# A change to a kernel

A Trainium2 kernel in raw Bass. Each change is traced through the code before it is run; then its result is given, and at the end why.

## The kernel

This version passes the check below. Parts that the changes do not touch are left out, as marked.

~~~python
from contextlib import ExitStack
import numpy as np
import concourse.bass as bass
from concourse import mybir
F32, BF16, I32 = mybir.dt.float32, mybir.dt.bfloat16, mybir.dt.int32
ACT = mybir.ActivationFunctionType
ALU = mybir.AluOpType
AX = mybir.AxisListType
P = 128
B, S, D = 8, 256, 256
NT = B * S // P
H, DH = 16, 16
HU = 8
# ... lines 14 to 42 left out
        if self.reg is None and self.c in SPLIT_AT:
# ... lines 44 to 46 left out
def wait(e, sem, value):
    if not isinstance(value, int):
        e.wait_ge(sem, value)
        if e.engine in TICKS:
            e.sem_inc(TICKS[e.engine], 1)
    elif value > 0:
        e.wait_ge(sem, value)
LOOP_FROM, LOOPS = 3, 2
GROUPS = ((0, 2), (2, 4), (4, 8), (8, 12), (12, 16))
# ... lines 56 to 70 left out
def attention(nc, top, a, K):
    x_sb, ctx_sb, gates, identf = K["x"], K["ctx"], K["gates"], K["identf"]
    rows_ln, route = K["ln_b"], K["route"]
    x, ctx_in, g_x, g_f = a["x"], a["ctx_1024"], a["g_xattn"], a["g_ffn"]
    with ExitStack() as ctx:
        sb = lambda n, s, d: ctx.enter_context(nc.sbuf_tensor("a_" + n, s, d))
        ps = lambda n, s, d: ctx.enter_context(nc.psum_tensor(n, s, d))
        sem = top
# ... lines 79 to 89 left out
        nm = sb("nm", [P, 2, HU, 2], F32)
# ... lines 91 to 95 left out
        rz = sb("rz", [P, 2, 4], F32)
# ... lines 97 to 101 left out
        M = ps("M", [P, 512], F32)
# ... lines 103 to 107 left out
        s_st, s_rs, s_dv, s_mr = sem("s_st"), sem("s_rs"), sem("s_dv"), sem("s_mr")
# ... lines 109 to 115 left out
        s_xw, s_zr, s_nm = sem("s_xw"), sem("s_zr"), sem("s_nm")
        lin = K["lin"]
# ... lines 118 to 120 left out
        logits = M[:, 0:NT * E0].rearrange("p (t e) -> p t e", e=E0)
        route.place_banks(xT_turned, logits)
        def sync(e):
            def load(dst, src, i, s):
                t0, t1 = GROUPS[i]
# ... lines 126 to 189 left out
        def pool(e):
# ... lines 191 to 242 left out
            def step(n):
# ... lines 244 to 278 left out
                if n.valid():
                    r = n.mod(4)
                    wait(e, s_pv, (n - 4).times(2, 3))
                    e.tensor_copy(v32[:, r, :, :, 0:DH],
                                  ctx_sb[:, bass.ds(n.tile(), 2), P * n.mod(2):P * n.mod(2) + P].rearrange(
# ... lines 284 to 305 left out
        def scalar(e):
            def normalise(n):
                wait(e, s_tt, (n - 2).times(1, 1))
                for c in range(2):
                    t = n.tile() + c
                    e.activation(qn[:, n.mod(2), c:c + 1, :], x_sb[:, bass.ds(t, 1), P * n.mod(2):P * n.mod(2) + P],
                                 ACT.Identity, bias=nmr[:, bass.ds(t, 1)], scale=rstd[:, bass.ds(t, 1)]).then_inc(s_qn, 1)
# ... lines 313 to 403 left out
        def vector(e):
# ... lines 405 to 408 left out
            def statistics(g):
                t0, t1 = GROUPS[g]
# ... lines 411 to 424 left out
            def ones(r):
# ... lines 426 to 428 left out
            def norm(m, g):
# ... lines 430 to 439 left out
                c0 = P * m.mod(2) + 4 * DH * g
# ... lines 441 to 528 left out
        def tensor(e):
# ... lines 530 to 545 left out
            def pass1(n, h):
# ... lines 547 to 550 left out
                for c in range(2):
                    dst = S1[h % 2]
# ... lines 553 to 640 left out
class Chain:
    def __init__(self, e, sem, count=0):
        self.e, self.sem, self.count = e, sem, count
    def __call__(self, ins):
        ins.then_inc(self.sem, 1)
        self.count += 1
        self.e.wait_ge(self.sem, self.count)
# ... lines 648 to 650 left out
E1 = 8
# ... lines 652 to 665 left out
    def __init__(self, sem, name, x_sb, tmp, eps=1e-5):
        self.stats, self.mv, self.vare, self.mhalf, self.rstd, self.nmr = tmp
        self.x, self.eps = x_sb, eps
        self.s_st, self.s_mv, self.s_var, self.s_rs, self.s_nm = (
            sem(name + n) for n in ("_stats", "_mv", "_var", "_rstd", "_nmr"))
# ... lines 671 to 690 left out
class Router:
    def __init__(self, sb, K):
        self.K = K
# ... lines 694 to 701 left out
        self.xT = flat[:, 1, :].rearrange("p (u a b t) -> p u a b t", a=2, b=2, t=P)
    def place_banks(self, T, logits):
        self.T, self.logits = T, logits
# ... lines 705 to 708 left out
    def normalise(self, e, first, end):
        e.wait_ge(self.norm.s_nm, 1 + max(g for g, (t0, _) in enumerate(NORM_GROUPS) if t0 <= first))
        for t in range(first, end):
            e.tensor_scalar(self.xn[:, t, :], self.K["x"][:, t, :], self.norm.rstd[:, t:t + 1], self.norm.nmr[:, t:t + 1],
                            ALU.mult, ALU.add).then_inc(self.s_ln, 1)
    def normalise_scalar(self, e, first, end):
        e.wait_ge(self.norm.s_nm, 1 + max(g for g, (t0, _) in enumerate(NORM_GROUPS) if t0 <= first))
        for t in range(first, end):
            e.activation(self.xn[:, t, :], self.K["x"][:, t, :], ACT.Identity, bias=self.norm.nmr[:, t:t + 1],
                         scale=self.norm.rstd[:, t:t + 1]).then_inc(self.s_la, 1)
# ... lines 719 to 752 left out
    c(e.tensor_reduce(mx, lg, axis=AX.X, op=ALU.max))
# ... lines 754 to 757 left out
def keep_clock(e, bank, K, n):
    for _ in range(n):
        e.matmul(bank, K["onesb"][:], K["onesb"][:, 0:1].to_broadcast([P, bank.shape[1]]), start=True, stop=True)
# ... lines 761 to 769 left out
    def __init__(self, sync, tensor, scalar, vector, pool, stored, gates=None, late=None):
        self.sync, self.tensor, self.scalar, self.vector, self.pool = sync, tensor, scalar, vector, pool
        self.stored, self.gates, self.late = stored, gates, late
def tile_banks(nc, ctx, pre):
    ps = lambda n, s: ctx.enter_context(nc.psum_tensor(pre + n, s, F32))
    HP, T = [ps(f"HP{i}", [P, NJ, P]) for i in range(2)], [ps(f"T{i}", [P, 512]) for i in range(2)]
    return HP, [ps(f"Y{i}", [P, 512]) for i in (1, 0)][::-1], T
def expert_tiles(nc, sem, pre, K, tiles, rows_dram, y_dram, table, func, cols, load, load_small, side, head, banks):
    w1, w2, s_w1, s_w2, ready = K["w1"], K["w2"], K["s_w1"], K["s_w2"], K["w_ready"]
    WR = len(s_w1)
    GR, YR = 8, 4
    AHEAD = GR - 2
    with ExitStack() as ctx:
        sb = lambda n, s, d: ctx.enter_context(nc.sbuf_tensor(pre + n, s, d))
# ... lines 784 to 789 left out
        HP, Y, T = banks
        states = [t[:] for t in T] + [HP[i // 2][:, i % 2 * 4:i % 2 * 4 + 4, :].rearrange("p a b -> p (a b)") for i in range(4)]
        turned, product = [t[:, 0:D] for t in T], [HP[1][:, 4 * i:4 * i + 4, :].rearrange("p a b -> p (a b)") for i in range(2)]
        s_rw = [sem(f"{pre}rw{i}") for i in range(GR)]
# ... lines 794 to 799 left out
        with nc.Block(no_gpsimd_drain=True) as block:
            @block.sync
            def _(e):
# ... lines 803 to 817 left out
                e.wait_ge(s_rw[1], 16)
                head.late(e)
                for n in range(tiles):
                    weights(n + (WR - 1), False)
# ... lines 822 to 827 stand in the diff
                side.load_rows(e)
            @block.tensor
            def _(e):
                def turn_rows(n):
                    wait(e, s_rw[n % GR], landed(n, GR))
                    wait(e, s_te, n - 1)
                    for k in range(2):
                        i = e.transpose(T[n % 2][:, P * k:P * k + P], rows[:, n % GR, P * k:P * k + P], K["identf"][:])
# ... lines 836 to 858 left out
                side.tensor_head(e, turned, product, Y[1][:, 0:D])
                turn_rows(0)
                for n in range(tiles + 1):
                    if n < tiles:
                        up(n)
                    if n == 0:
                        side.tensor_free(e, NT)
                    if n + 1 < tiles:
                        turn_rows(n + 1)
                    if n == 2:
# ... lines 869 to 875 stand in the diff
            def _(e):
                head.scalar(e)
                side.scalar_head(e, turned, product)
                for n in range(tiles):
# ... lines 880 to 882 left out
                    for j in range(NJ):
                        if j % 4 == 0:
                            wait(e, s_hp, 2 * n + j // 4 + 1)
                        i = e.activation(hT[:, r, j, :], HP[r][:, j, :], func, bias=col[:, n % 4, j:j + 1])
                        if j % 4 == 3:
# ... lines 888 to 893 stand in the diff
                    r = n % 2
                    wait(e, s_t, n + 1)
# ... lines 896 to 904 left out
                side.vector_head(e)
                evac(0)
                side.complete(e, 0)
                for n in range(tiles + 1):
                    if n + 1 < tiles:
                        evac(n + 1)
                    side.vector(e, n, Y[1][:, 0:D])
# ... lines 912 to 917 stand in the diff
                    r = n % GR
                    wait(e, s_t, n - GR + 1)
                    e.indirect_dma_start(rows[:, r], None, rows_dram, bass.IndirectOffsetOnAxis(ap=table[:, n, 0:1], axis=0),
                                         bounds_check=TOK - 1, oob_is_err=False).then_inc(s_rw[r], 16)
# ... lines 922 to 929 left out
                for n in range(tiles + 1):
                    if n + AHEAD < tiles:
                        fetch(n + AHEAD)
# ... lines 933 to 938 stand in the diff
    return n + sum(mixed_tile(m) is not None for m in range(n))
def last_entry(n):
    return entry_of(n) + (mixed_tile(n) is not None)
def top2_tiles(nc, sem, K, table, table2, cols, load, load_small, load_lane, load_lane_small, out, s_gt, head, banks):
# ... lines 943 to 945 left out
    GR, YR = 8, 4
    AHEAD = GR - 2
    with ExitStack() as ctx:
        sb = lambda n, s: ctx.enter_context(nc.sbuf_tensor("e1_" + n, s, F32))
# ... lines 950 to 957 left out
        HP, Y, T = banks
        flatHP = [v[:].rearrange("p j t -> p (j t)") for v in HP]
        s_rw = [sem(f"e1_rw{i}") for i in range(GR)]
# ... lines 961 to 982 left out
        with nc.Block(no_gpsimd_drain=True) as block:
# ... lines 984 to 1139 left out
            def _(e):
# ... lines 1141 to 1159 left out
                def add_biases(n):
# ... lines 1161 to 1164 left out
                    for b in range(2):
                        half = slice(512 * b, 512 * b + 512)
# ... lines 1167 to 1232 left out
    for dst, pattern, base, mul in ((place, [[1, P]], 0, 0), (part, [[0, NT]], 0, 1), (ttile, [[1, NT]], k * NT, 0)):
# ... lines 1234 to 1280 left out
def switch_layer(nc, sem, a, K, before):
    gates, route = K["gates"], K["route"]
    with ExitStack() as ctx:
        sb = lambda n, s, d: ctx.enter_context(nc.sbuf_tensor("b_" + n, s, d))
# ... lines 1285 to 1288 left out
        lin = K["lin"]
        lin.place(ctx, nc)
        with ExitStack() as c2:
            sb2 = lambda n, s, d: c2.enter_context(nc.sbuf_tensor("b_" + n, s, d))
            lg, w, ex = (sb2(n, [P, NT, E0], F32) for n in ("lg", "w", "ex"))
# ... lines 1294 to 1300 left out
            t1 = sb2("t1", [P, 8, NT], F32)
# ... lines 1302 to 1307 left out
            s_cn, s_ex, s_r2, s_io, s_tab, s_oh = (sem("b_" + n) for n in ("cn", "ex", "r2", "io", "tab", "oh"))
# ... lines 1309 to 1425 left out
            def load_small(e, n, col, s_col, b2, s_b2):
                e.dma_start(col, b1T[:, bass.ds(n.times(NJ), NJ)]).then_inc(s_col, 16)
                e.dma_start(b2, a["L0_ffn_b2"][bass.ds(n.times(1), 1), :].to_broadcast([P, D])).then_inc(s_b2, 16)
            expert_tiles(nc, sem, "e0_", K, E0, K["rows"], K["y0"], table, ACT.Relu, NJ, load, load_small, lin,
                         Head(route_sync, route_tensor, route_scalar, route_vector, route_pool, stored, late=late), banks)
def load_w0(e, a, n, second, dst, s):
    if second:
        src = a["L0_ffn_W2"].rearrange("e (j p) d -> p (e j) d", p=P)[:, bass.ds(n.times(NJ), NJ), :]
    else:
        src = a["L0_ffn_W1"].rearrange("e (k p) f -> p (e k) f", p=P)[:, bass.ds(n.times(2), 2), :]
    e.dma_start(dst, src).then_inc(s, 16)
# ... lines 1437 to 1439 left out
class KeysValues:
    def __init__(self, a, sb, sem, K, rows):
# ... lines 1442 to 1451 stand in the diff
        self.s_wkv, self.s_w, self.n_w = sem("c_wkv"), sem("c_w"), 16 * 8
        self.s_y0 = [sem(f"c_y0{i}") for i in range(len(Y0_GROUPS))]
# ... lines 1454 to 1468 left out
    def load_rows(self, e):
        for (t0, t1), s in zip(Y0_GROUPS, self.s_y0):
            e.dma_start(self.y0[:, t0:t1, :], self.K["y0"].rearrange("(t p) d -> p t d", p=P)[:, t0:t1, :]).then_inc(s, 16)
    def load_kv(self, e):
        half = lambda n: self.a["L1_xattn_" + n].rearrange("(k p) n -> p k n", p=P)
        e.dma_start(self.wkv[:, :, 0:D], half("wk")).then_inc(self.s_wkv, 16)
        e.dma_start(self.wkv[:, :, D:2 * D], half("wv")).then_inc(self.s_wkv, 16)
    def load(self, e):
        a, s = self.a, self.s_w
        half = lambda n: a["L1_xattn_" + n].rearrange("(k p) n -> p k n", p=P)
        row = lambda n: a["L1_xattn_" + n].rearrange("(o n) -> o n", o=1)
        e.dma_start(self.wq[:], half("wq")).then_inc(s, 16)
        e.dma_start(self.wd[:], half("dense_w")).then_inc(s, 16)
        e.dma_start(self.gam[:], row("ln_gamma").to_broadcast([P, D])).then_inc(s, 16)
        e.dma_start(self.bet[:], row("ln_beta").to_broadcast([P, D])).then_inc(s, 16)
        e.dma_start(self.db[:], row("dense_b")).then_inc(s, 16)
# ... lines 1485 to 1494 stand in the diff
        c(e.affine_select(out=headm[:], in_=headm[:], compare_op=ALU.is_ge, fill=0.0, base=0,
                          pattern=[[-DH, HU]], channel_multiplier=1))
        c(e.affine_select(out=headm[:], in_=headm[:], compare_op=ALU.is_ge, fill=0.0, base=DH - 1,
                          pattern=[[DH, HU]], channel_multiplier=-1))
        c(e.tensor_copy(mask[:, 0:P].rearrange("p (h d) -> p h d", d=DH),
                        headm[:].unsqueeze(2).to_broadcast([P, HU, DH])))
        c(e.tensor_copy(mask[:, P:HW], headm[:]))
    def state(self, e, b, bank, s):
        for h in range(2):
            for c in range(2):
                t = 2 * b + c
                i = e.matmul(bank[:, 0:P + 1] if h == 0 else bank[:, D:D + P + 1], self.key[:, t, P * h:P * h + P],
                             self.values[:, self.slot(t), (P + 1) * h:(P + 1) * h + P + 1], start=(c == 0), stop=(c == 1))
        i.then_inc(s, 1)
    def block_diagonal(self, e, b, bank, s):
# ... lines 1510 to 1523 left out
        sb = lambda n, s: ctx.enter_context(nc.sbuf_tensor("kv_" + n, s, F32))
        self.st, self.mv, self.rs = sb("st", [P, 2, 2, 6]), sb("mv", [P, 2, 2, 2]), sb("rs", [P, 2, 2])
        self.tk = sb("tk", [P, 2, 2 * D])
        self.ones = sb("ones", [P, P])
# ... lines 1528 to 1532 left out
    def constants(self, e):
        e.memset(self.ones[:], 1.0 / D).then_inc(self.s_kg, 1)
# ... lines 1535 to 1611 left out
        for i, raw in enumerate((self.key[:, t, :], self.value(t))):
# ... lines 1613 to 1616 left out
    def complete(self, e, t):
        r = t % 2
        e.wait_ge(self.s_ks, t + 1)
        e.reciprocal(self.rs[:, r, :], self.rs[:, r, :]).then_inc(self.s_kf, 1)
        wait(e, self.s_kd, t - 1)
        for i, raw in enumerate((self.key[:, t, :], self.value(t))):
            e.scalar_tensor_tensor(self.tk[:, r, D * i:D * i + D], raw, self.mv[:, r, i, 0:1],
                                   self.gam[:], ALU.subtract, ALU.mult).then_inc(self.s_kf, 1)
        for i in range(2):
            e.wait_ge(self.s_kf, 5 * t + 2 + i)
            e.scalar_tensor_tensor(self.tk[:, r, D * i:D * i + D], self.tk[:, r, D * i:D * i + D], self.rs[:, r, i:i + 1],
                                   self.bet[:], ALU.mult, ALU.add).then_inc(self.s_kf, 1)
        e.wait_ge(self.s_kf, 5 * t + 4)
        e.tensor_scalar(self.key[:, t, :], self.tk[:, r, 0:D], 0.0, EPS_K, ALU.max, ALU.add).then_inc(self.s_kz, 1)
# ... lines 1631 to 1642 left out
    def pool(self, e, n):
# ... lines 1644 to 1649 left out
        if n < NT:
            t = n
            em = self.ccol[:, t:t + 1]
# ... lines 1653 to 1659 left out
VW = D + 2
LEAD = 2
# ... lines 1662 to 1679 stand in the diff
        rs = sb("rs", [P, 2, 1])
        qh = sb("qh", [P, 2, D])
        qT, qr = sb("qT", [P, 2, 2, P]), sb("qr", [P, 2, 2, P])
        zr = sb("zr", [P, 2, 2, HU])
# ... lines 1684 to 1709 stand in the diff
        (s_cst, s_gb, s_db, s_kv, s_bd, s_ad, s_tx, s_xe, s_u, s_bn, s_rc, s_ap, s_qt, s_qe, s_rl, s_at, s_z, s_an, s_ot, s_oe,
         s_dd, s_d2, s_r2, s_dn, s_gm, s_x2) = (sem("c_" + n) for n in (
             "cst", "gb", "dbt", "kv", "bd", "ad", "tx", "xe", "u", "bn", "rc", "ap", "qt", "qe", "rl", "at", "z", "an", "ot", "oe",
             "dd", "d2", "r2", "dn", "gm", "x2"))
        LAG = 8
        END = NT + LAG + 4
# ... lines 1716 to 1733 stand in the diff
                    e.dma_start(flat[b, :, P * (t % 2):P * (t % 2) + P, :].rearrange("h n d -> n h d"),
                                att[:, t % 4, :].rearrange("p (h d) -> p h d", d=DH)).then_inc(s_fl[b % 2], 16)
                e.wait_ge(s_fl[b % 2], 32 * (b // 2 + 1))
                for t in (2 * b, 2 * b + 1):
                    wait(e, s_ot, t - 3)
# ... lines 1739 to 1744 stand in the diff
            c = Chain(e, s_cst)
            c(e.memset(eps[:, 0:1], EPS_LN * 1e-5))
            c(e.memset(eps[:, 1:2], EPS_LN))
            c(e.memset(eps[:, 2:3], EPS_Z * EPS_Z))
# ... lines 1749 to 1760 stand in the diff
            def rectified(t):
                r = t % 2
                e.wait_ge(s_qe, t + 1)
                wait(e, s_at, t - 1)
                e.tensor_tensor(qr[:, r], qT[:, r], eps[:, 3:4].unsqueeze(2).to_broadcast([P, 2, P]), ALU.add).then_inc(s_rl, 1)
# ... lines 1766 to 1789 stand in the diff
            def key_values(b):
                wait(e, s_bd, 2 * (b - STATES_EARLY - 1))
                lin.state(e, b, banks[b % 2], s_kv)
            def turn_x(t):
                e.wait_ge(s_ad, t + 1)
                wait(e, s_xe, t)
                for k in range(2):
                    i = e.transpose(TX[:, P * k:P * k + P], x_sb[:, t, P * k:P * k + P], K["identf"][:])
                i.then_inc(s_tx, 1)
            def queries(t):
# ... lines 1800 to 1806 stand in the diff
                wait(e, s_qe, t)
                for h in range(2):
                    i = e.transpose(QT[:, P * h:P * h + P], qh[:, t % 2, P * h:P * h + P], K["identf"][:])
                i.then_inc(s_qt, 1)
# ... lines 1811 to 1864 stand in the diff
                    turn_x(i - 1)
                if 0 <= i - 4 < NT:
                    attend(i - 4)
                if 0 <= i - LAG < NT:
# ... lines 1869 to 1885 stand in the diff
                    if t == t0:
                        e.wait_ge(s, 16)
                e.activation(y0[:, t, :], y0[:, t, :], ACT.Copy, scale=K["gk0"][:, t:t + 1]).then_inc(s_yg, 1)
# ... lines 1889 to 1891 left out
            def move_x(t):
                e.wait_ge(s_tx, t + 1)
                wait(e, s_u, t - 1)
                e.activation(xT[:, t % 2].rearrange("p k t -> p (k t)"), TX[:, 0:D], ACT.Copy).then_inc(s_xe, 1)
# ... lines 1896 to 1902 stand in the diff
                for h in range(2):
                    i = e.activation(qT[:, t % 2, h, :], QT[:, P * h:P * h + P], ACT.Relu,
                                     bias=lin.ccol[:, NT + 2 + h:NT + 3 + h], scale=lin.ccol[:, NT + h:NT + h + 1])
                i.then_inc(s_qe, 1)
            def root(t):
                e.wait_ge(s_vq, t + 1)
                e.activation(rs[:, t % 2], rs[:, t % 2], ACT.Sqrt, bias=eps[:, 0:1]).then_inc(s_sq, 1)
            def root_out(t):
                e.wait_ge(s_d2, 2 * t + 2)
                e.activation(rs2[:, t % 2], mv2[:, t % 2, 1:2], ACT.Sqrt, bias=eps[:, 1:2]).then_inc(s_s2, 1)
            def move_out(t):
                e.wait_ge(s_ot, t + 1)
                wait(e, s_dd, t - 1)
                e.activation(aT[:, t % 2].rearrange("p k t -> p (k t)"), OT[:, 0:D], ACT.Copy).then_inc(s_oe, 1)
# ... lines 1917 to 1930 stand in the diff
                if 0 <= i - LAG - 1 < NT:
                    root_out(i - LAG - 1)
                if 0 <= i - 2 < NT:
                    root(i - 2)
                if 0 <= i - LAG < NT:
                    move_out(i - LAG)
# ... lines 1937 to 1939 left out
                    apply(i - 2)
# ... lines 1941 to 1954 stand in the diff
                lin.block_diagonal(e, b, banks[b % 2], s_bd)
            def add_expert(t):
                e.wait_ge(s_yg, t + 1)
                e.tensor_tensor(x_sb[:, t, :], x_sb[:, t, :], y0[:, t, :], ALU.add).then_inc(s_ad, 1)
            def measure_x(t):
                e.wait_ge(s_ad, t + 1)
                e.bn_stats(st[:, t % 4, 0, :], x_sb[:, t, :]).then_inc(s_bn, 1)
            def measure(t):
                r = t % 2
                e.wait_ge(s_u, t + 1)
                e.bn_stats(st[:, t % 4, 1, :], U[r]).then_inc(s_bn, 1)
# ... lines 1966 to 1971 left out
                wait(e, s_ap, t - 1)
                e.scalar_tensor_tensor(rs[:, r], mvx[:, r, 1:2], EPS_LN, mvu[:, r, 1:2], ALU.mult, ALU.add).then_inc(s_vq, 1)
            def inverse(t):
                e.wait_ge(s_sq, t + 1)
                e.reciprocal(rs[:, t % 2], rs[:, t % 2]).then_inc(s_rc, 1)
            def inverse_out(t):
                e.wait_ge(s_s2, t + 1)
                e.reciprocal(rs2[:, t % 2], rs2[:, t % 2]).then_inc(s_r2, 1)
            def divide(t):
# ... lines 1981 to 1984 left out
                e.tensor_scalar(zr[:, r], AT[:, :, P:HW], EPS_K, None, ALU.add).then_inc(s_z, 1)
# ... lines 1986 to 1988 left out
                e.tensor_tensor(att[:, t % 4, :].rearrange("p (h g d) -> p h g d", h=2, d=DH),
                                AT[:, :, 0:P].rearrange("p h (g d) -> p h g d", d=DH),
                                zr[:, r].unsqueeze(3).to_broadcast([P, 2, HU, DH]), ALU.mult).then_inc(s_an, 1)
            def measure_out(t):
                e.wait_ge(s_dd, t + 1)
                e.bn_stats(st2[:, t % 2, :], DN[t % 2]).then_inc(s_d2, 1)
                e.wait_ge(s_d2, 2 * t + 1)
                e.bn_aggr(mv2[:, t % 2, :], st2[:, t % 2, :]).then_inc(s_d2, 1)
            def measure_z(t):
                e.wait_ge(s_x2, t + 1)
# ... lines 1999 to 2015 stand in the diff
                    add_expert(i)
                if i < NT:
                    measure_x(i)
                if STATES_EARLY <= i < B:
# ... lines 2020 to 2022 left out
                if 0 <= i - LAG - 1 < NT:
# ... lines 2024 to 2041 stand in the diff
    par, lg = K["top"]["par"], K["top"]["lg"]
    with ExitStack() as ctx:
        sb = lambda n, s, d=F32: ctx.enter_context(nc.sbuf_tensor("d_" + n, s, d))
# ... lines 2045 to 2052 left out
        def entry(e, n, k, top):
            return e.value_load(etab[0:1, k, bass.ds(n.times(1), 1)], min_val=0, max_val=top)
        def load(e, n, second, dst, s, free):
# ... lines 2056 to 2061 left out
            e.dma_start(dst, src, **({} if n.reg is None and n.c < 2 else {"cond": new})).then_inc(s, 16)
# ... lines 2063 to 2066 left out
        def load_lane(e, c, l, second, dst, s):
# ... lines 2068 to 2072 left out
            e.dma_start(dst, src, cond=lane_entry(e, c, l, 1, 1)).then_inc(s, 16)
        def load_lane_small(e, c, l, col, s_col, b1, s_b1, b2, s_b2):
            x = lane_entry(e, c, l, 0, E1 - 1)
            e.dma_start(col, par[:, bass.ds(x, 1), NJ:N_COL]).then_inc(s_col, 16)
            e.dma_start(b1, a["L1_ffn_b1"][bass.ds(x, 1), :].to_broadcast([LANE, FF])).then_inc(s_b1, 16)
            e.dma_start(b2, a["L1_ffn_b2"][bass.ds(x, 1), :].to_broadcast([LANE, D])).then_inc(s_b2, 16)
        def load_small(e, n, col, s_col, b2, s_b2):
            x = entry(e, n, 0, E1 - 1)
            e.dma_start(col, par[:, bass.ds(x, 1), :]).then_inc(s_col, 16)
# ... lines 2082 to 2093 left out
        with ExitStack() as c2:
            sb2 = lambda n, s, d=F32: c2.enter_context(nc.sbuf_tensor("d_" + n, s, d))
# ... lines 2096 to 2100 left out
            t1 = sb2("t1", [P, 12, NT])
# ... lines 2102 to 2127 left out
            s_cn, s_ex, s_r2, s_io = (sem("d_" + n) for n in ("cn", "ex", "r2", "io"))
# ... lines 2129 to 2299 left out
def program(nc, a, out):
    with ExitStack() as ctx:
        sb = lambda n, s, d: ctx.enter_context(nc.sbuf_tensor(n, s, d))
        sem = lambda n: ctx.enter_context(nc.semaphore(n))
        K = {"x": sb("x_sb", [P, NT + 2, D], F32), "ctx": sb("ctx_sb", [P, NT + 2, D], F32),
             "gates": sb("gates", [P, 8], F32)}
        for q in (mybir.EngineType.Pool, mybir.EngineType.SP):
            TICKS[q] = ctx.enter_context(nc.semaphore(f"tick_{len(TICKS)}"))
        K["identf"] = sb("identf", [P, P], F32)
        K["onesf"] = sb("onesf", [1, P], F32)
        K["onesb"] = sb("onesb", [P, P], BF16)
# ... lines 2311 to 2324 left out
        K["lin"] = KeysValues(a, sb, sem, K, rows)
        K["route"] = Router(sb, K)
        K["z"] = rows
        K["top"] = {"par": sb("top_par", [P, E1, N_COL], F32), "lg": sb("top_lg", [P, NT, E1], F32)}
        K["s_kept"] = sem("s_kept")
        with expert_weights(nc, sem, "w0_", K, 4):
            K["w_ready"] = 4
            K["lin"].stage()
            with Phase(nc) as phase:
# ... lines 2334 to 2336 left out
                states = ExitStack()
# ... lines 2338 to 2357 left out
~~~

## The check

Each version is built for the chip and then run in the instruction-level simulator with its race detector on. The run must end, and the outputs must be finite and agree with the reference within bounds. A version can fail by a data race, a semaphore race, a deadlock, NaN or inf, wrong values, a read of memory that it has not written, or a refusal by the build. The simulator fills memory that was never written with NaN and refuses most reads of bytes that still belong to an earlier tile.

## Change 1, to the kernel above

~~~diff
--- before.py
+++ after.py
@@ -822,6 +822,7 @@
                     weights(n + (WR - 2), True)
                     if n + 2 < tiles:
                         small(n + 2)
+                    side.load_router(e, n - 4)
                 e.wait_ge(s_h, 2 * tiles)
                 for r in range(YR):
                     e.wait_ge(s_st[r], landed(tiles - 1 - (tiles - 1 - r) % YR, YR))
@@ -869,7 +870,9 @@
                         e.wait_ge(side.s_cw, 2)
                     if n >= 1:
                         down(n - 1)
+                side.turn_router(e, states[4])
                 side.tensor_tail(e, states)
+                side.sum_router(e, states[5])
                 e.wait_ge(s_y, tiles - 1)
                 keep_clock(e, Y[0][:], K, 4)
             @block.scalar
@@ -888,6 +891,7 @@
                             i.then_inc(s_h, 1)
                     if n + LEAD < NT:
                         side.scalar(e, n + LEAD)
+                side.keep_router(e, states[4])
             @block.vector
             def _(e):
                 def evac(n):
@@ -912,6 +916,8 @@
                     if n >= 1:
                         out(n - 1)
                 side.vector_tail(e, states)
+                side.centre_router(e, states[5])
+                e.wait_ge(side.s_rz, 1)
             @block.gpsimd
             def _(e):
                 def fetch(n):
@@ -933,6 +939,7 @@
                     side.pool(e, n)
                     if n >= 1:
                         store(n - 1)
+                side.scale_router(e)
 def mixed_tile(n):
     return SEQ[n] - PAIRS if SEQ[n] >= PAIRS else None
 def entry_of(n):
@@ -1442,10 +1449,13 @@
         self.a, self.K, self.key = a, K, rows
         self.wkv = sb("c_wkv", [P, 2, 2 * D], F32)
         self.ctxT = sb("c_ctxT", [P, 2, 2, P], F32)
-        self.wq = sb("c_wq", [P, 2, D], F32)
-        self.wd = sb("c_wd", [P, 2, D], F32)
+        self.wq_all, self.wd_all = sb("c_wq", [P, 2, D + E1], F32), sb("c_wd", [P, 2, D + E1], F32)
+        self.wq, self.wd = self.wq_all[:, :, 0:D], self.wd_all[:, :, 0:D]
         self.gam, self.bet = sb("c_gam", [P, D], F32), sb("c_bet", [P, D], F32)
-        self.db = sb("c_db", [1, D], F32)
+        self.db_all = sb("c_db", [1, D + E1], F32)
+        self.db = self.db_all[:, 0:D]
+        self.s_raw, self.s_rp, self.s_rc, self.s_rw, self.s_rs, self.s_rz = (
+            sem("c_" + n) for n in ("raw", "params_turned", "params_kept", "router_scaled", "router_sums", "router_centred"))
         self.crow = sb("c_row", [ROWS, P], F32)
         self.ccol = sb("c_col", [P, ROWS], F32)
         self.values = K["ctx"][:].rearrange("p t d -> p (t d)")[:, 0:VSLOTS * VW].rearrange("p (t w) -> p t w", w=VW)
@@ -1485,10 +1495,45 @@
         e.dma_start(self.crow[0:NT, :], a["mask_BxS2_ff1"].rearrange("b (c p) -> (b c) p", p=P)).then_inc(s, 16)
         e.dma_start(self.crow[NT:NT + 2, :], a["L1_xattn_ln_gamma"].rearrange("(k p) -> k p", p=P)).then_inc(s, 16)
         e.dma_start(self.crow[NT + 2:ROWS, :], a["L1_xattn_ln_beta"].rearrange("(k p) -> k p", p=P)).then_inc(s, 16)
+    def load_router(self, e, n):
+        a, raw = self.a, self.raw
+        half = lambda m: a["L1_ffn_" + m].rearrange("e (k i) -> (e k) i", i=P)
+        line = lambda m: a["L1_ffn_" + m].rearrange("(k i) -> k i", i=P)
+        pieces = [(raw[R_B1:R_G, :], a["L1_ffn_b1"].rearrange("e (j i) -> (e j) i", i=P)), (raw[R_G:R_B, :], half("ln_g")),
+                  (raw[R_B:R_W, :], half("ln_b")), (raw[R_W:R_RG, :], half("router_w")), (raw[R_RG:R_RB, :], line("rn_g")),
+                  (raw[R_RB:R_END, :], line("rn_b")),
+                  (self.rb[:], a["L1_ffn_router_b"].rearrange("(o n) -> o n", o=1).to_broadcast([P, E1]))]
+        if 0 <= n < len(pieces):
+            e.dma_start(*pieces[n]).then_inc(self.s_raw, 16)
+    def turn_router(self, e, bank):
+        e.wait_ge(self.s_raw, 16 * 7)
+        e.transpose(bank[:, 0:R_END], self.raw[:], self.K["identf"][0:R_END, 0:R_END]).then_inc(self.s_rp, 1)
+    def keep_router(self, e, bank):
+        e.wait_ge(self.s_rp, 1)
+        e.activation(self.colT[:], bank[:, 0:R_END], ACT.Copy).then_inc(self.s_rc, 1)
+    def scale_router(self, e):
+        e.wait_ge(self.s_rc, 1)
+        for k in range(2):
+            for i, r0 in enumerate((R_RG, R_RB)):
+                m = e.tensor_scalar(self.wrb[:, k, E1 * i:E1 * i + E1], self.colT[:, R_W + k:R_RG:2],
+                                    self.colT[:, r0 + k:r0 + k + 1], None, ALU.mult)
+        m.then_inc(self.s_rw, 1)
+    def sum_router(self, e, bank):
+        e.wait_ge(self.s_rw, 1)
+        for k in range(2):
+            i = e.matmul(bank[:, 0:2 * E1], self.ones[:], self.wrb[:, k, :], start=(k == 0), stop=(k == 1))
+        i.then_inc(self.s_rs, 1)
+    def centre_router(self, e, bank):
+        e.wait_ge(self.s_rs, 1)
+        for k in range(2):
+            e.scalar_tensor_tensor(self.wq_all[:, k, D:D + E1], bank[:, 0:E1], -1.0, self.wrb[:, k, 0:E1], ALU.mult, ALU.add)
+        e.scalar_tensor_tensor(self.rbw[:], bank[:, E1:2 * E1], float(D), self.rb[:], ALU.mult, ALU.add).then_inc(self.s_rz, 1)
     def place_states(self, ctx, nc):
         sb = lambda n, s: ctx.enter_context(nc.sbuf_tensor("kv_" + n, s, F32))
         self.headm, self.mask = sb("headm", [P, HU]), sb("mask", [P, HW])
         self.bd = sb("bd", [P, B, 2, HW])
+        self.raw, self.colT = sb("raw", [R_END, P]), sb("colT", [P, R_END])
+        self.wrb, self.rb, self.rbw = sb("wrb", [P, 2, 2 * E1]), sb("rb", [P, E1]), sb("rbw", [P, E1])
     def head_mask(self, e):
         c, headm, mask = Chain(e, self.s_hm), self.headm, self.mask
         c(e.memset(headm[:], 1.0))
@@ -1662,18 +1707,20 @@
 Y0_GROUPS = ((0, 2), (2, 6), (6, NT))
 VSLOTS = 17
 STATES_EARLY = 4
+SHIFTED, SHIFT_AT = ((0, 6), (6, 12), (12, NT)), (8, 14, 18)
 N_COL = NJ + 4
 R_B1, R_G, R_B, R_W, R_RG, R_RB, R_END = 0, 64, 80, 96, 112, 114, 116
 EPS_Z = 1e-5
 def linear_attention(nc, sem, a, K, out, states):
     x_sb, gates, lin = K["x"], K["gates"], K["lin"]
-    wq, wd, db, gam, bet = lin.wq, lin.wd, lin.db, lin.gam, lin.bet
+    wq, wd, db, gam, bet = lin.wq_all, lin.wd_all, lin.db_all, lin.gam, lin.bet
+    DE = D + E1
     with ExitStack() as ctx:
         sb = lambda n, s, d=F32: states.enter_context(nc.sbuf_tensor("c_" + n, s, d))
         ps = lambda n: ctx.enter_context(nc.psum_tensor("c_" + n, [P, 512], F32))
         y0, s_y0 = lin.y0, lin.s_y0
         bd = lin.bd
-        dbt, dbr, db3 = sb("dbt", [1, 3, D], BF16), sb("dbr", [1, D]), sb("db3", [3, D], BF16)
+        dbt, dbr, db3 = sb("dbt", [1, 3, DE], BF16), sb("dbr", [1, DE]), sb("db3", [3, DE], BF16)
         xT = sb("xT", [P, 2, 2, P])
         st = sb("st", [P, 4, 2, 6])
         mvx, mvu = sb("mvx", [P, 2, 2]), sb("mvu", [P, 2, 2])
@@ -1684,26 +1731,27 @@
         att, mixed = sb("att", [P, 4, D]), sb("mixed", [P, 4, D])
         K["lane_biases"], K["lane_hidden"] = att[:].rearrange("p n d -> p (n d)"), lin.wkv[:].rearrange("p k n -> p (k n)")
         aT = sb("aT", [P, 2, 2, P])
-        dn = sb("dn", [P, 2, D])
+        dn = sb("dn", [P, 2, DE])
         st2, mv2, rs2 = sb("st2", [P, 2, 6]), sb("mv2", [P, 2, 2]), sb("rs2", [P, 2, 1])
         eps = sb("eps", [P, 4])
         top = K["top"]
-        raw, colT, rb = sb("raw", [R_END, P]), sb("colT", [P, R_END]), sb("rb", [P, E1])
-        onesq, wr, wb = sb("onesq", [P, P]), sb("wr", [P, 2, E1]), sb("wb", [P, 2, E1])
-        rbw = sb("rbw", [P, E1])
+        colT, rbw = lin.colT, lin.rbw
+        onesq, gw, bw = sb("onesq", [P, P]), sb("gw", [P, 2, E1]), sb("bw", [P, 2, E1])
+        wdT, dbT, bwr = sb("wdT", [P, 2, 2, P]), sb("dbT", [P, 2]), sb("bwr", [P, E1])
+        xw, lsum, nm = sb("xw", [P, NT, E1]), sb("lsum", [P, NT, E1]), sb("nm", [P, NT, 1])
         std, mvd, rd = sb("std", [P, NT, 6]), sb("mvd", [P, NT, 2]), sb("rd", [P, NT, 1])
-        z, zT = K["z"], sb("zT", [P, 4, 2, P])
+        z = K["z"]
         flat = nc.dram_tensor("c_flat", [B, H, S, DH], F32, kind="Internal").ap()
         TX, QT, OT, AT = (ps(n) for n in ("TX", "QT", "OT", "AT"))
-        params = AT[:, 0:R_END]
+        WT, WS = AT.rearrange("p (n k i) -> p n k i", n=2, i=P), OT
         AT = AT[:, 0:2 * HW].rearrange("p (h w) -> p h w", h=2)
         UB, DNB = ([ps(f"{n}{i}") for i in range(2)] for n in ("U", "DN"))
         U, DN = ([v[:, 0:D] for v in ring] for ring in (UB, DNB))
+        UW = [v[:, D:DE] for v in UB]
         banks = DNB
-        ZT, LG = [TX[:, 0:D], UB[1][:, 0:D]], UB[0][:, 0:NT * E1].rearrange("p (t e) -> p t e", e=E1)
-        s_raw, s_cl, s_wr, s_rbm, s_rb = (sem("c_" + n) for n in ("raw", "cl", "wr", "rbm", "rbw"))
-        s_ds, s_rz, s_zi, s_zz, s_zt, s_ze, s_lg, s_lge = (
-            sem("c_" + n) for n in ("ds", "rz", "zi", "zz", "zt", "ze", "lg", "lge"))
+        s_gw, s_wt, s_wk, s_ws, s_we, s_bw = (
+            sem("c_" + n) for n in ("gains", "dense_turned", "dense_kept", "folded", "folded_kept", "shift_added"))
+        s_ds, s_rz, s_zi, s_zz, s_nm, s_lge = (sem("c_" + n) for n in ("ds", "rz", "zi", "zz", "nm", "lge"))
         s_fl = [sem(f"c_fl{i}") for i in range(2)]
         s_mi = [sem(f"c_mi{i}") for i in range(4)]
         s_vq, s_sq, s_s2, s_d3, s_yg = sem("c_vq"), sem("c_sq"), sem("c_s2"), sem("c_d3"), sem("c_yg")
@@ -1716,18 +1764,6 @@
         def tiles_at(i):
             return [t for t in range(NT) if max(t + LAG + 2, NT + 1 + t // 2) == i]
         def sync(e):
-            half = lambda n: a["L1_ffn_" + n].rearrange("e (k i) -> (e k) i", i=P)
-            line = lambda n: a["L1_ffn_" + n].rearrange("(k i) -> k i", i=P)
-            e.dma_start(raw[R_B1:R_G, :], a["L1_ffn_b1"].rearrange("e (j i) -> (e j) i", i=P)).then_inc(s_raw, 16)
-            e.dma_start(raw[R_G:R_B, :], half("ln_g")).then_inc(s_raw, 16)
-            e.dma_start(raw[R_B:R_W, :], half("ln_b")).then_inc(s_raw, 16)
-            e.dma_start(raw[R_W:R_RG, :], half("router_w")).then_inc(s_raw, 16)
-            e.dma_start(raw[R_RG:R_RB, :], line("rn_g")).then_inc(s_raw, 16)
-            e.dma_start(raw[R_RB:R_END, :], line("rn_b")).then_inc(s_raw, 16)
-            e.dma_start(rb[:], a["L1_ffn_router_b"].rearrange("(o n) -> o n", o=1).to_broadcast([P, E1])).then_inc(s_raw, 16)
-            e.wait_ge(s_db, 4)
-            for j in range(3):
-                e.dma_start(db3[j:j + 1, :], dbt[0:1, j, :]).then_inc(s_d3, 16)
             for b in range(B):
                 for t in (2 * b, 2 * b + 1):
                     e.wait_ge(s_an, t + 1)
@@ -1739,6 +1775,10 @@
                     e.dma_start(mixed[:, t % 4, :],
                                 flat[b].rearrange("h (r i) d -> (h r) (i d)", i=DH)[P * (t % 2):P * (t % 2) + P, :]
                                 ).then_inc(s_mi[t % 4], 16)
+                if b == 0:
+                    e.wait_ge(s_db, 4)
+                    for j in range(3):
+                        e.dma_start(db3[j:j + 1, :], dbt[0:1, j, :]).then_inc(s_d3, 16)
             store_rows(e, out.rearrange("b s d -> (b s) d"), x_sb, K["s_kept"], ready=lambda g: e.wait_ge(s_x2, GT * g + GT))
             store_rows(e, K["rows"], z, K["s_kept"], ready=lambda g: e.wait_ge(s_zz, GT * g + GT))
         def pool(e):
@@ -1749,12 +1789,23 @@
             c(e.memset(onesq[:], 1.0))
             c(e.memset(eps[:, 3:4], EPS_K))
             assert c.count == 5
-            d = Chain(e, s_db)
-            d(e.tensor_copy(dbt[:, 0, :], db[:]))
-            d(e.tensor_tensor(dbr[:], db[:], dbt[:, 0, :], ALU.subtract))
-            d(e.tensor_copy(dbt[:, 1, :], dbr[:]))
-            d(e.tensor_tensor(dbt[:, 2, :], dbr[:], dbt[:, 1, :], ALU.subtract))
-            assert d.count == 4
+            for k in range(2):
+                for dst, c0 in ((gw, NT), (bw, NT + 2)):
+                    m = e.tensor_scalar(dst[:, k, :], wq[:, k, D:DE], lin.ccol[:, c0 + k:c0 + k + 1], gates[:, 3:4], ALU.mult, ALU.mult)
+            m.then_inc(s_gw, 1)
+            def shift_parts():
+                e.wait_ge(s_we, 3)
+                d = Chain(e, s_db)
+                d(e.tensor_copy(dbt[:, 0, :], db[:]))
+                d(e.tensor_tensor(dbr[:], db[:], dbt[:, 0, :], ALU.subtract))
+                d(e.tensor_copy(dbt[:, 1, :], dbr[:]))
+                d(e.tensor_tensor(dbt[:, 2, :], dbr[:], dbt[:, 1, :], ALU.subtract))
+                assert d.count == 4
+            def shift_logits(t0, t1):
+                e.wait_ge(s_we, 3)
+                e.wait_ge(s_ap, t1)
+                e.tensor_tensor(xw[:, t0:t1, :], xw[:, t0:t1, :], bwr[:].unsqueeze(1).to_broadcast([P, t1 - t0, E1]), ALU.add
+                                ).then_inc(s_bw, 1)
             for w in (gam, bet):
                 e.tensor_scalar(w[:], w[:], gates[:, 3:4], None, ALU.mult).then_inc(s_gb, 1)
             e.wait_ge(s_gb, 2)
@@ -1766,24 +1817,27 @@
             def scaled(t):
                 r = t % 2
                 e.wait_ge(s_dn, t + 1)
-                e.tensor_tensor(dn[:, r], dn[:, r], gam[:], ALU.mult).then_inc(s_gm, 1)
+                v = dn[:, r, 0:D]
+                e.tensor_tensor(v, v, gam[:], ALU.mult).then_inc(s_gm, 1)
+                e.wait_ge(s_bw, 1 + sum(t >= t1 for t0, t1 in SHIFTED))
+                e.tensor_tensor(lsum[:, t, :], dn[:, r, D:DE], xw[:, t, :], ALU.add)
                 e.wait_ge(s_gm, 2 * t + 1)
-                e.tensor_tensor(dn[:, r], dn[:, r], bet[:], ALU.add).then_inc(s_gm, 1)
+                e.tensor_tensor(v, v, bet[:], ALU.add).then_inc(s_gm, 1)
                 e.wait_ge(s_gm, 2 * t + 2)
-                e.tensor_tensor(x_sb[:, t, :], x_sb[:, t, :], dn[:, r], ALU.add).then_inc(s_x2, 1)
+                e.tensor_tensor(x_sb[:, t, :], x_sb[:, t, :], v, ALU.add).then_inc(s_x2, 1)
             def columns():
-                e.wait_ge(s_cl, 2)
                 for dst, r0, n in ((0, R_B1, NJ), (NJ, R_G, 2), (NJ + 2, R_B, 2)):
                     e.tensor_copy(top["par"][:, :, dst:dst + n], colT[:, r0:r0 + n * E1].rearrange("p (e n) -> p e n", n=n))
-                for k in range(2):
-                    for dst, r0 in ((wr, R_RG), (wb, R_RB)):
-                        i = e.tensor_scalar(dst[:, k, :], colT[:, R_W + k:R_RG:2], colT[:, r0 + k:r0 + k + 1], None, ALU.mult)
-                i.then_inc(s_wr, 1)
             for i in range(END):
-                if i == 4:
+                if i == 2:
                     columns()
                 if 0 <= i - 3 < NT:
                     rectified(i - 3)
+                if i == 5:
+                    shift_parts()
+                for (t0, t1), at in zip(SHIFTED, SHIFT_AT):
+                    if i == at:
+                        shift_logits(t0, t1)
                 if 0 <= i - LAG - 1 < NT:
                     scaled(i - LAG - 1)
         def tensor(e):
@@ -1800,7 +1854,7 @@
                 e.wait_ge(s_xe, t + 1)
                 wait(e, s_ap, t - 1)
                 for k in range(2):
-                    i = e.matmul(U[t % 2], xT[:, t % 2, k, :], wq[:, k, :], start=(k == 0), stop=(k == 1))
+                    i = e.matmul(UB[t % 2][:, 0:DE], xT[:, t % 2, k, :], wq[:, k, :], start=(k == 0), stop=(k == 1))
                 i.then_inc(s_u, 1)
             def turn_q(t):
                 e.wait_ge(s_ap, t + 1)
@@ -1811,54 +1865,50 @@
             def attend(t):
                 e.wait_ge(s_rl, t + 1)
                 wait(e, s_bd, 2 * (t // 2 + 1 - STATES_EARLY))
-                e.wait_ge(s_cl, 2)
+                wait(e, s_wk, 1 if t == 0 else 0)
                 wait(e, s_an, t)
                 for h in range(2):
                     i = e.matmul(AT[:, h, :], qr[:, t % 2, h, :], bd[:, t // 2, h, :], start=True, stop=True)
                 i.then_inc(s_at, 1)
             def turn_out(t):
                 e.wait_ge(s_mi[t % 4], 16 * (t // 4 + 1))
+                wait(e, s_we, 3 if t == 0 else 0)
                 wait(e, s_oe, t)
                 for h in range(2):
                     i = e.transpose(OT[:, P * h:P * h + P], mixed[:, t % 4, P * h:P * h + P], K["identf"][:])
                 i.then_inc(s_ot, 1)
             def dense(t, ahead):
                 wait(e, s_dn, t - 1)
-                e.wait_ge(s_rb, 1)
                 keep_clock(e, DNB[t % 2][:], K, ahead)
                 e.wait_ge(s_oe, t + 1)
                 e.wait_ge(s_bd, 2 * (B - STATES_EARLY))
                 for k in range(2):
-                    e.matmul(DN[t % 2], aT[:, t % 2, k, :], wd[:, k, :], start=(k == 0), stop=False)
+                    e.matmul(DNB[t % 2][:, 0:DE], aT[:, t % 2, k, :], wd[:, k, :], start=(k == 0), stop=False)
                 wait(e, s_d3, 48 if t == 0 else 0)
-                e.matmul(DN[t % 2], K["onesb"][0:3, :], db3[:], start=False, stop=True).then_inc(s_dd, 1)
-            def turn_params():
-                e.wait_ge(s_raw, 16 * 7)
-                e.transpose(params, raw[:], K["identf"][0:R_END, 0:R_END]).then_inc(s_cl, 1)
-            def router_bias():
-                e.wait_ge(s_wr, 1)
+                e.matmul(DNB[t % 2][:, 0:DE], K["onesb"][0:3, :], db3[:], start=False, stop=True).then_inc(s_dd, 1)
+            def turn_dense():
+                for n in range(2):
+                    for k in range(2):
+                        e.transpose(WT[:, n, k, :], wd[:, k, P * n:P * n + P], K["identf"][:])
+                for n in range(2):
+                    i = e.transpose(WS[:, n:n + 1], db[0:1, P * n:P * n + P], K["identf"][0:1, 0:1])
+                i.then_inc(s_wt, 1)
+            def fold():
+                e.wait_ge(s_wk, 2)
+                e.wait_ge(s_gw, 1)
                 e.wait_ge(s_cst, 5)
-                e.wait_ge(s_bd, 2 * (B - 1 - STATES_EARLY))
                 for k in range(2):
-                    i = e.matmul(DNB[0][:, 0:E1], onesq[:], wb[:, k, :], start=(k == 0), stop=(k == 1))
-                i.then_inc(s_rbm, 1)
-            def turn_z(t):
-                e.wait_ge(s_zz, t + 1)
-                wait(e, s_ze, t - 1)
-                for k in range(2):
-                    i = e.transpose(ZT[t % 2][:, P * k:P * k + P], z[:, t, P * k:P * k + P], K["identf"][:])
-                i.then_inc(s_zt, 1)
-            def logits(t):
-                e.wait_ge(s_ze, t + 1)
-                for k in range(2):
-                    i = e.matmul(LG[:, t, :], zT[:, t % 4, k, :], wr[:, k, :], start=(k == 0), stop=(k == 1))
-                i.then_inc(s_lg, 1)
+                    for n in range(2):
+                        e.matmul(WS[:, 8 + E1 * k:8 + E1 * k + E1], wdT[:, n, k, :], gw[:, n, :], start=(n == 0), stop=(n == 1))
+                for n in range(2):
+                    e.matmul(WS[0:1, 32:32 + E1], dbT[:, n:n + 1], gw[:, n, :], start=(n == 0), stop=(n == 1))
+                for n in range(2):
+                    i = e.matmul(WS[:, 48:48 + E1], onesq[:], bw[:, n, :], start=(n == 0), stop=(n == 1))
+                i.then_inc(s_ws, 1)
             keep_clock(e, QT[:], K, 6)
             for i in range(END):
-                if i > NT + LAG:
-                    keep_clock(e, QT[:], K, 4)
                 if 0 <= i - LAG - 1 < NT:
-                    dense(i - LAG - 1, 0 if i < NT else 4 if i < NT + 2 else 2)
+                    dense(i - LAG - 1, 0 if i < NT else 4 if i < NT + 2 else 0)
                 if 0 <= i - 3 < NT:
                     turn_q(i - 3)
                 if 0 <= i - 1 < NT:
@@ -1869,17 +1919,16 @@
                     turn_out(i - LAG)
                 if 0 <= i - 1 < NT:
                     queries(i - 1)
-                if i == 2:
-                    turn_params()
-                if i == 8:
-                    router_bias()
+                if i == 1:
+                    turn_dense()
+                if i == 3:
+                    fold()
                 if STATES_EARLY <= i + 1 < B:
                     key_values(i + 1)
-                for t in tiles_at(i - 2):
-                    logits(t)
-                for t in tiles_at(i - 1):
-                    turn_z(t)
-            e.wait_ge(s_lge, 1)
+                if i >= NT + 2:
+                    wait(e, s_xe, NT)
+                    keep_clock(e, TX[:], K, 5)
+            e.wait_ge(s_lge, NT)
         def scalar(e):
             def gated(t):
                 for (t0, t1), s in zip(Y0_GROUPS, s_y0):
@@ -1896,7 +1945,17 @@
             def apply(t):
                 e.wait_ge(s_rc, t + 1)
                 wait(e, s_qt, t - 1)
+                e.activation(xw[:, t, :], UW[t % 2], ACT.Copy)
                 e.activation(qh[:, t % 2, :], U[t % 2], ACT.Copy, scale=rs[:, t % 2]).then_inc(s_ap, 1)
+            def keep_dense():
+                e.wait_ge(s_wt, 1)
+                e.activation(wdT[:], WT, ACT.Copy).then_inc(s_wk, 1)
+                e.activation(dbT[:], WS[:, 0:2], ACT.Copy).then_inc(s_wk, 1)
+            def keep_folded():
+                e.wait_ge(s_ws, 1)
+                e.activation(wd[:, :, D:DE], WS[:, 8:8 + 2 * E1].rearrange("p (k e) -> p k e", e=E1), ACT.Copy).then_inc(s_we, 1)
+                e.activation(db[:, D:DE], WS[0:1, 32:32 + E1], ACT.Copy).then_inc(s_we, 1)
+                e.activation(bwr[:], WS[:, 48:48 + E1], ACT.Copy).then_inc(s_we, 1)
             def move_q(t):
                 e.wait_ge(s_qt, t + 1)
                 wait(e, s_rl, t - 1)
@@ -1917,14 +1976,13 @@
             def apply_out(t):
                 e.wait_ge(s_r2, t + 1)
                 wait(e, s_x2, t - 1)
-                e.activation(dn[:, t % 2, :], DN[t % 2], ACT.Copy, scale=rs2[:, t % 2]).then_inc(s_dn, 1)
+                e.activation(dn[:, t % 2, :], DNB[t % 2][:, 0:DE], ACT.Copy, scale=rs2[:, t % 2]).then_inc(s_dn, 1)
             def root_z(t):
                 e.wait_ge(s_ds, 2 * t + 2)
                 e.activation(rd[:, t], mvd[:, t, 1:2], ACT.Sqrt, bias=eps[:, 2:3], scale=1.0 + EPS_Z).then_inc(s_rz, 1)
-            def move_z(t):
-                e.wait_ge(s_zt, t + 1)
-                wait(e, s_lg, t - 3)
-                e.activation(zT[:, t % 4].rearrange("p k t -> p (k t)"), ZT[t % 2], ACT.Copy).then_inc(s_ze, 1)
+            def normalise(t):
+                e.wait_ge(s_nm, t + 1)
+                e.activation(z[:, t, :], x_sb[:, t, :], ACT.Identity, bias=nm[:, t], scale=rd[:, t]).then_inc(s_zz, 1)
             for i in range(END):
                 if 0 <= i - 1 < NT:
                     move_x(i - 1)
@@ -1941,14 +1999,15 @@
                 if 0 <= i - LAG - 1 < NT:
                     apply_out(i - LAG - 1)
                 if i == 2:
-                    e.wait_ge(s_cl, 1)
-                    e.activation(colT[:], params, ACT.Copy).then_inc(s_cl, 1)
+                    keep_dense()
+                if i == 4:
+                    keep_folded()
                 if i + 2 < NT:
                     gated(i + 2)
-                for t in tiles_at(i - 1):
-                    move_z(t)
                 for t in tiles_at(i):
                     root_z(t)
+                for t in tiles_at(i - 1):
+                    normalise(t)
         def vector(e):
             def block_diagonal(b):
                 e.wait_ge(s_kv, b + 1 - STATES_EARLY)
@@ -1999,17 +2058,18 @@
                 e.bn_stats(std[:, t, :], x_sb[:, t, :]).then_inc(s_ds, 1)
                 e.wait_ge(s_ds, 2 * t + 1)
                 e.bn_aggr(mvd[:, t, :], std[:, t, :]).then_inc(s_ds, 1)
-            def normalise(t):
+            def complete(t):
                 e.wait_ge(s_rz, t + 1)
                 e.reciprocal(rd[:, t], rd[:, t]).then_inc(s_zi, 1)
                 e.wait_ge(s_zi, t + 1)
-                e.tensor_scalar(z[:, t, :], x_sb[:, t, :], mvd[:, t, 0:1], rd[:, t], ALU.subtract, ALU.mult).then_inc(s_zz, 1)
+                e.scalar_tensor_tensor(top["lg"][:, t, :], lsum[:, t, :], rd[:, t], rbw[:], ALU.mult, ALU.add).then_inc(s_lge, 1)
+                e.scalar_tensor_tensor(nm[:, t], mvd[:, t, 0:1], -1.0, rd[:, t], ALU.mult, ALU.mult).then_inc(s_nm, 1)
             for i in range(END):
                 if 0 <= i - LAG - 1 < NT:
                     measure_out(i - LAG - 1)
                 for t in tiles_at(i - 1):
                     if t < NT - 2:
-                        normalise(t)
+                        complete(t)
                 if 0 <= i - 2 < NT:
                     measure(i - 2)
                 if i < NT:
@@ -2024,18 +2084,11 @@
                     inverse_out(i - LAG - 1)
                 if 0 <= i - 4 < NT:
                     divide(i - 4)
-                if i == 8:
-                    e.wait_ge(s_raw, 16 * 7)
-                    e.wait_ge(s_rbm, 1)
-                    e.tensor_tensor(rbw[:], DNB[0][:, 0:E1], rb[:], ALU.add).then_inc(s_rb, 1)
                 for t in tiles_at(i):
                     measure_z(t)
                     if t >= NT - 2:
-                        normalise(t)
-            e.wait_ge(s_lg, NT)
-            e.wait_ge(s_rb, 1)
-            e.tensor_tensor(top["lg"][:], LG, rbw[:].unsqueeze(1).to_broadcast([P, NT, E1]), ALU.add).then_inc(s_lge, 1)
-            e.wait_ge(s_lge, 1)
+                        complete(t)
+            e.wait_ge(s_lge, NT)
         return Head(sync, tensor, scalar, vector, pool, None)
 def top2_layer(nc, sem, a, K, out, before):
     x_sb, gates = K["x"], K["gates"]
~~~

### Trace

1. Hunks in order.
- Expert phase: sync adds `load_router(e, n - 4)`; tensor adds `turn_router`/`sum_router` on `states[4]`, `states[5]`; scalar, vector and pool add `keep_router`, `centre_router`, `scale_router`.
- `KeysValues`: `wq_all`, `wd_all`, `db_all` gain E1=8 columns; six semaphores; `raw`, `colT`, `wrb`, `rb`, `rbw` in `place_states`.
- `linear_attention` set-up: DE=264; `gw`, `bw`, `wdT`, `dbT`, `bwr`, `xw`, `lsum`, `nm` added; `zT` and the z banks gone; WT is bank AT, WS is bank OT.
- sync: raw loads leave, `db3` loads move after b==0.
- pool: `gw`/`bw`, `shift_parts`, `shift_logits`, wider `scaled`.
- tensor: wider U and DN, `turn_dense`, `fold`; z transposes and logits removed; clock matmuls on TX.
- scalar: `xw` copy, `keep_dense`, `keep_folded`, `normalise`. vector: `complete`, `s_lge` counts to NT.

2. Do all seven router loads happen? Pieces 0..6 need n=4..10. The same scalar loop issues `side.scalar(e, n + LEAD)` once per tile up to NT-1=15, so full coverage needs at least 14 trips; E0's line is left out. Then `s_raw` ends at 112, which `wait_ge(self.s_raw, 16 * 7)` requires in full. The rows 0:64, 64:80, 80:96, 96:112, 112:114, 114:116 cover all 116.

3. Are banks `states[4]` and `states[5]` free? They are the two 2 KiB halves of `HP[1]`. The last `up` fills it, scalar reads it into `hT`, and `down(tiles - 1)` precedes `turn_router` in tensor order. The body of `down` is left out, but its operand is `hT`, whose completion is `s_h`. `tensor_tail` takes early states; STATES_EARLY=4 points to `states[0..3]`, body left out. Nothing printed collides.

4. Can the router chain hang? sync loads, tensor `s_rp`, scalar `s_rc`, pool `s_rw`, tensor `s_rs`, vector `s_rz`. Pool reaches `scale_router` after `store(tiles-1)`, which needs vector's `out(tiles-1)`, inside the loop before `vector_tail`. Tensor issues `tensor_tail` before waiting `s_rw`. No backward edge appears.

5. Arithmetic: `ones` holds 1/D, so bank columns 0:8 hold the mean of `wrb`, and `wq_all[:, k, D:DE]` gets weight minus mean. Columns 8:16 times D plus `rb` give the router bias. Slice `R_W + k:R_RG:2` is 8 columns, matching E1. VectorE takes one PSUM input per instruction, which the Trainium skill allows. `rb` is ordered through the chain from `s_raw`.

6. Extended operands: who writes columns D:DE? `wq` by vector, closed by `e.wait_ge(side.s_rz, 1)` at the end of that block. `wd` and `db` by `keep_folded`. `dense(0)` reads `wd` after `turn_out(0)`, which waits `s_we` 3 on the same queue; `shift_parts` also waits `s_we` 3. The eight `load` DMAs still give `n_w`=128 and write 0:D only.

7. `fold`: WT[:, n, k, :] is the transpose of `wd[:, k, P*n:P*n+P]`, and `wdT[:, n, k, :]` as stationary gives rows of wd times `gw[:, n, :]`: correct. `gw` carries gamma and the gate, `bw` beta and the gate; `onesq` is 1.0, so `bwr` is the full sum on every partition. In WS each group opens and closes before the next starts. Clearing the bank's bits leaves data intact, as the Trainium skill's PSUM page says, so earlier columns survive.

8. Could fold overwrite `WS[:, 0:2]` early, or collide with scalar? `fold` waits `s_wk` 2, after both scalar copies. `attend(0)` waits `s_wk` 1 before writing AT; `turn_out(0)` waits `s_we` 3 before writing OT. Closed. Width 264 fp32 is 1056 bytes, inside one bank.

9. Early trips for deadlock. Tensor i=1 issues `turn_dense`; scalar i=2 runs `keep_dense`; tensor i=3 runs `fold`, needing only pool set-up (`s_gw`, `s_cst` 5); scalar i=4 runs `keep_folded`; pool i=5 runs `rectified(2)` then `shift_parts`. `rectified(2)` needs `attend(0)` at tensor i=4, which needs `s_wk` 1.

10. `shift_logits`: at i=8 it waits `s_ap` 6; `rectified(5)` just before already implies that. At i=14 it waits 12 (`rectified(11)` first), at i=18 it waits 16. `scaled(0)` at i=9 wants `s_bw` 1, `scaled(6)` at 15 wants 2, `scaled(12)` at 21 and `scaled(15)` at 24 want 3. All counts match.

11. `xw[:, t, :]` has no increment of its own; the next activation increments `s_ap`. ScalarE is strict FIFO by the Trainium skill, so the later completion covers it. Queries refill the U bank only after `s_ap`. `apply_out` waits `s_x2` t-1, so `dn[:, r, D:DE]` is consumed before reuse.

12. Removed waits: `s_rb` and `s_rbm` guarded DNB[0] for the bias matmul, which is gone. The remaining `s_bd` 8 guards the states in DNB, and `s_dn` t-1 precedes clock matmuls there. TX clock matmuls wait `s_xe` NT, after the last copy.

13. z now comes from scalar. `complete(t)` writes `rd`, waits `s_zi`, then writes `lg` and `nm`; `normalise(t)` waits `s_nm` t+1. `nm` = -mean·rd, so z keeps its value. z aliases `lin.key`; vector waited `s_kv` for those reads long before giving `s_nm`, so scalar inherits the order. `tiles_at`: t=0,1 at 17, t=12,13 at 23, t=14 at 24, t=15 at 25; scalar normalises 15 at 26 < END=28. At i=24 vector's `complete(14)` needs `root_z(14)` from scalar i=24, whose earlier work needs only `measure_out(15)`, `inverse_out(15)` and pool's `scaled(13)`, all issued before. `normalise(12..13)` follows `root_z(14)`. No cycle.

14. Logits: rd·(rs2·(o·wd+db)·gw + x·Wc + bwr) + rbw equals the old z·wr plus bias, because the weight is centred. `s_lge` rises NT times and both waits ask NT.

15. Is every operand form legal? `WT ... AT.rearrange(...)` is called directly on the PSUM tensor rather than on `AT[:]`, unlike the neighbouring lines; whether the handle offers it is not shown. Hidden lines use `lin.wq`, now a strided slice, and a view merging k with n would fail there. About 1.2 KiB more per partition is live in the first layer; totals are left out. Neither turns into a shown fault.

16. No traced access lacks an order and no wait lacks its count. The riskiest new access is the fold in bank OT, closed by `wait(e, s_we, 3 if t == 0 else 0)`. The residual risk is a build refusal from unseen view handling. The forecast is a pass.

Verdict before the run: it passes the check (chance of passing: 77 in 100).

### Result

The version passed the check.

## Why change 1 passed

A near version failed with a data race:

~~~text
PsumBankConflict: PSUM bank conflict (core 0): DVE READ(c_DN0) and the earlier Activation READ(c_DN0) both use PSUM bank 6, partitions 0-31, and nothing orders them: the earlier instruction is Activation instruction #437 and engine DVE is only synchronized with Activation instructions through #431.
Prior Instruction I-11872 : ACT Activation wait:S[c_r2]>=1 out=[dt.float32@c_dn_set:[[512, 128], [1, 256]]] in=[dt.float32@c_DN0_set:[[512, 128], [1, 256]], 0, dt.float32@c_rs2_set:[[2, 128], [1, 1]], 0] func=ActivationFunctionType.Copy  update:S[c_dn]++1
[cut]
~~~

From that version to this one:

~~~diff
--- before.py
+++ after.py
@@ -1732,5 +1732,5 @@
         K["lane_biases"], K["lane_hidden"] = att[:].rearrange("p n d -> p (n d)"), lin.wkv[:].rearrange("p k n -> p (k n)")
         aT = sb("aT", [P, 2, 2, P])
-        dn = sb("dn", [P, 2, D])
+        dn = sb("dn", [P, 2, DE])
         st2, mv2, rs2 = sb("st2", [P, 2, 6]), sb("mv2", [P, 2, 2]), sb("rs2", [P, 2, 1])
         eps = sb("eps", [P, 4])
@@ -1748,8 +1748,8 @@
         UB, DNB = ([ps(f"{n}{i}") for i in range(2)] for n in ("U", "DN"))
         U, DN = ([v[:, 0:D] for v in ring] for ring in (UB, DNB))
-        UW, DW = ([v[:, D:DE] for v in ring] for ring in (UB, DNB))
+        UW = [v[:, D:DE] for v in UB]
         banks = DNB
-        s_gw, s_wt, s_wk, s_ws, s_we, s_bw, s_ls = (
-            sem("c_" + n) for n in ("gains", "dense_turned", "dense_kept", "folded", "folded_kept", "shift_added", "lsum"))
+        s_gw, s_wt, s_wk, s_ws, s_we, s_bw = (
+            sem("c_" + n) for n in ("gains", "dense_turned", "dense_kept", "folded", "folded_kept", "shift_added"))
         s_ds, s_rz, s_zi, s_zz, s_nm, s_lge = (sem("c_" + n) for n in ("ds", "rz", "zi", "zz", "nm", "lge"))
         s_fl = [sem(f"c_fl{i}") for i in range(2)]
@@ -1818,9 +1818,12 @@
                 r = t % 2
                 e.wait_ge(s_dn, t + 1)
-                e.tensor_tensor(dn[:, r], dn[:, r], gam[:], ALU.mult).then_inc(s_gm, 1)
+                v = dn[:, r, 0:D]
+                e.tensor_tensor(v, v, gam[:], ALU.mult).then_inc(s_gm, 1)
+                e.wait_ge(s_bw, 1 + sum(t >= t1 for t0, t1 in SHIFTED))
+                e.tensor_tensor(lsum[:, t, :], dn[:, r, D:DE], xw[:, t, :], ALU.add)
                 e.wait_ge(s_gm, 2 * t + 1)
-                e.tensor_tensor(dn[:, r], dn[:, r], bet[:], ALU.add).then_inc(s_gm, 1)
+                e.tensor_tensor(v, v, bet[:], ALU.add).then_inc(s_gm, 1)
                 e.wait_ge(s_gm, 2 * t + 2)
-                e.tensor_tensor(x_sb[:, t, :], x_sb[:, t, :], dn[:, r], ALU.add).then_inc(s_x2, 1)
+                e.tensor_tensor(x_sb[:, t, :], x_sb[:, t, :], v, ALU.add).then_inc(s_x2, 1)
             def columns():
                 for dst, r0, n in ((0, R_B1, NJ), (NJ, R_G, 2), (NJ + 2, R_B, 2)):
@@ -1877,5 +1880,4 @@
             def dense(t, ahead):
                 wait(e, s_dn, t - 1)
-                wait(e, s_ls, t - 1)
                 keep_clock(e, DNB[t % 2][:], K, ahead)
                 e.wait_ge(s_oe, t + 1)
@@ -1975,5 +1977,5 @@
                 e.wait_ge(s_r2, t + 1)
                 wait(e, s_x2, t - 1)
-                e.activation(dn[:, t % 2, :], DN[t % 2], ACT.Copy, scale=rs2[:, t % 2]).then_inc(s_dn, 1)
+                e.activation(dn[:, t % 2, :], DNB[t % 2][:, 0:DE], ACT.Copy, scale=rs2[:, t % 2]).then_inc(s_dn, 1)
             def root_z(t):
                 e.wait_ge(s_ds, 2 * t + 2)
@@ -2057,14 +2059,8 @@
                 e.wait_ge(s_ds, 2 * t + 1)
                 e.bn_aggr(mvd[:, t, :], std[:, t, :]).then_inc(s_ds, 1)
-            def weigh(t):
-                r = t % 2
-                e.wait_ge(s_r2, t + 1)
-                e.wait_ge(s_bw, 1 + sum(t >= t1 for t0, t1 in SHIFTED))
-                e.scalar_tensor_tensor(lsum[:, t, :], DW[r], rs2[:, r], xw[:, t, :], ALU.mult, ALU.add).then_inc(s_ls, 1)
             def complete(t):
                 e.wait_ge(s_rz, t + 1)
                 e.reciprocal(rd[:, t], rd[:, t]).then_inc(s_zi, 1)
                 e.wait_ge(s_zi, t + 1)
-                e.wait_ge(s_ls, t + 1)
                 e.scalar_tensor_tensor(top["lg"][:, t, :], lsum[:, t, :], rd[:, t], rbw[:], ALU.mult, ALU.add).then_inc(s_lge, 1)
                 e.scalar_tensor_tensor(nm[:, t], mvd[:, t, 0:1], -1.0, rd[:, t], ALU.mult, ALU.mult).then_inc(s_nm, 1)
@@ -2089,6 +2085,4 @@
                 if 0 <= i - 4 < NT:
                     divide(i - 4)
-                if 0 <= i - LAG - 1 < NT:
-                    weigh(i - LAG - 1)
                 for t in tiles_at(i):
                     measure_z(t)
~~~

The place that could most easily break is the logit sum, which needs the eight extra columns of each dense bank. In this version only ScalarE takes them out: `e.activation(dn[:, t % 2, :], DNB[t % 2][:, 0:DE], ACT.Copy, scale=rs2[:, t % 2])` copies all 264 columns, and Pool adds `dn[:, r, D:DE]` to `xw` in SBUF after `s_dn`.

VectorE's remaining read of the dense result in that bank is `measure_out`; its earlier `block_diagonal` on the same bank is fenced by the wait for `s_bd` in `dense`. `measure_out` is ordered ahead of the copy through `s_d2`, `root_out`, `inverse_out` and `s_r2`. The bank's next reads wait for `dense(t + 2)`, whose `wait(e, s_dn, t - 1)` requires the copy to be done.

The near version let VectorE's `weigh` read `DW[r]` after waiting `s_r2` and `s_bw`, neither of which follows the copy. `apply_out` waits on the same `s_r2`. The message reports a DVE read of `c_DN0` against Activation #437, the copy waiting `S[c_r2]>=1`, with DVE synchronised only through #431. The DVE instruction is cut, but `weigh(0)` is the only printed DVE read of that bank that no wait places before or after this copy.

The rule comes from the message, and the Trainium skill's PSUM page agrees: two engines on one bank and quadrant need an order, even for two reads in different columns.

On a chip. No chip run of this version is shown, and a pass in the simulator leaves that open.

The trace in hindsight. The forecast was right, but no step compared VectorE's and ScalarE's reads of one DN bank, where the near version failed. Step 12 came closest, checking only TensorE's writes there; step 11 closed the `xw` order and the `dn` reuse.

Step 15 is false in "About 1.2 KiB more per partition". `raw` 512, `colT` 464, `wrb` 128, `rb` 32 and `rbw` 32 make 1,168 bytes, and the extra `wq_all`, `wd_all` and `db_all` columns add 160: 1,328 bytes, about 1.3 KiB.

Steps 2, 3 and 4 rested on left-out lines: the value of `E0`, `tensor_tail`, `down` and `store`; `states[0..3]` was a guess. Step 9 is false in "needing only pool set-up": `fold` also waits for `s_wk` 2, which ScalarE's `keep_dense` gives, as step 8 says. Step 2's "same scalar loop" is loose: the router loads stand in sync's own loop over `range(tiles)`. The pass settles step 15's doubts about `AT.rearrange`, the `lin.wq` slice and space.

To carry over. When a change makes a second engine read extra columns of a PSUM bank, check that one of the two engines' reads of that bank and quadrant waits for the other's; a shared upstream semaphore orders neither read against the other.
